# A change to a kernel

A Trainium2 kernel in raw Bass. Each change is traced through the code before it is run; then its result is given, and at the end why.

## The inputs

From the reference program:

~~~python
kernel_name = 'mk_decoder_postln_d1_seqx_r8_d9b96c'
~~~

The reference program's inputs, by name, type and shape:

~~~text
x: float32 [1, 1024, 128]
ctx_1024: float32 [1, 6404, 128]
L0_attn_U: float32 [128, 32]
L0_xattn_Wq: float32 [128, 128]
L0_xattn_bq: float32 [128]
L0_xattn_Wk: float32 [128, 128]
L0_xattn_bk: float32 [128]
L0_xattn_Wv: float32 [128, 128]
L0_xattn_bv: float32 [128]
L0_xattn_Wo: float32 [128, 128]
L0_xattn_bo: float32 [128]
L0_ffn_clip_x: float32 [1]
L0_ffn_clip_down: float32 [1]
L0_ffn_w_gate: float32 [352, 128]
L0_ffn_w_up: float32 [352, 128]
L0_ffn_w_down: float32 [128, 352]
~~~

## The kernel

This version passes the check below. Parts that the changes do not touch are left out, as marked.

~~~python
from contextlib import ExitStack
import concourse.bass as bass
from concourse import mybir
F32 = mybir.dt.float32
BF16 = mybir.dt.bfloat16
I32 = mybir.dt.int32
ALU = mybir.AluOpType
ACT = mybir.ActivationFunctionType
AX = mybir.AxisListType
P = 128
D = 128
R = 32
T = 1024
TQ = T // P
HQ = 512
S = 6404
NT = -(-S // P)
LAST = S - (NT - 1) * P
CT = 3
NC = NT // CT
CK = CT * P
H = 16
DH = D // H
G = 4
NG = H // G
KR = 96
BU = 3
BPC = CT * G // BU
NP = 4
AHEAD = 3
PHASES = NG * (T // HQ)
LAST_UNITS = (CT - 1) * G + 1
LAST_BPC = LAST_UNITS // BU
BPP = (NC - 1) * BPC + LAST_BPC
HALF = NG * BPP
BLOCKS = PHASES * BPP
I = 352
IT = -(-I // P)
ISPANS = [(P, 0, 2), (I - 2 * P, 2, 3)]
EPS = 1e-5
QMAX = 127.0
ROUND = 1.5 * 2.0 ** 23
SCORE_LIMIT = 60.0
SCALE = float(DH) ** -0.5
assert NT == NC * CT and BPC == NP and NC % 4 == 1 and LAST <= P // G
assert LAST_UNITS % BU == 0 and HALF % NP == 0 and BLOCKS % (2 * NP) == 0
def decoder_layer(nc, x, ctx_in, U, Wq, bq, Wk, bk, Wv, bv, Wo, bo, clip_x, clip_down,
                  w_gate, w_up, w_down, out, score_limit=SCORE_LIMIT):
    stack = ExitStack()
    with stack:
        def sb(name, shape, dt=F32):
            return stack.enter_context(nc.sbuf_tensor(name, shape, dt))
        def sem(name):
            return stack.enter_context(nc.semaphore(name))
        k_parts_dram = nc.dram_tensor("k_parts_dram", [NC, 3, P, CK], BF16, kind="Internal")
        q_parts_dram = nc.dram_tensor("q_parts_dram", [2, 3, P, HQ], BF16, kind="Internal")
        shift_dram = nc.dram_tensor("shift_dram", [2, NG, 3, G, HQ], BF16, kind="Internal")
        ps = stack.enter_context(nc.psum_tensor("ps", [P, 8, 512], F32))
        ACC = [6, 7]
# ... lines 60 to 95 left out
        x2 = sb("x2", [P, TQ, D])
        ctx_nat = sb("ctx_nat", [P, 4, CT, D])
        ctx_t = sb("ctx_t", [P, 2, CK])
        kf = sb("kf", [P, 2, CK])
# ... lines 100 to 113 left out
        v_op = sb("v_op", [P, 2, CT, G * (DH + 1)])
        probs = sb("probs", [P, NP, BU, 512])
# ... lines 116 to 162 left out
        k_loaded = [sem("k_loaded0"), sem("k_loaded1")]
        q_loaded = [sem("q_loaded0"), sem("q_loaded1")]
        v_staged = sem("v_staged")
        scores_done, probs_ready, values_done = sem("scores_done"), sem("probs_ready"), sem("values_done")
# ... lines 167 to 173 left out
            def __init__(self, engine, semaphore):
                self.engine, self.semaphore, self.count = engine, semaphore, 0
            def step(self, instruction):
                self.count += 1
                instruction.then_inc(self.semaphore, 1)
                self.engine.wait_ge(self.semaphore, self.count)
# ... lines 180 to 183 left out
        def row_bc(ap):
            v = ap.rearrange("(a n) -> a n", a=1)
            return bass.AP(v.tensor, v.offset, [[0, P], [1, ap.shape[0]]])
        block = stack.enter_context(nc.Block())
        def load_k(sp, slot, chunk, group, signal, counter, count):
            src = k_parts_dram[chunk, 0, group, :].rearrange("(d k) t -> d (k t)", k=G)
            offsets = [sp.snap(src.offset + a * (P * CK)) for a in range(3)]
            sp.wait_ge(counter, count)
            for a in range(3):
                sp.dma_start(k_op[32 * a:32 * a + 24, slot, :, :].rearrange("p k t -> p (k t)"),
                             bass.AP(src.tensor, offsets[a], [[0, 3]] + [list(v) for v in src.ap])
                             ).then_inc(signal, 16)
        def load_q(sp, slot, half, group_rows, group, signal, counter=None, count=None):
            src = q_parts_dram[half, 0, group_rows, :].rearrange("(d k) t -> d (k t)", k=G)
            src = bass.AP(src.tensor, sp.snap(src.offset), [[P * HQ, 3]] + [list(v) for v in src.ap])
            if counter is not None:
                sp.wait_ge(counter, count)
            for a in range(3):
                sp.dma_start(q_op[32 * a:32 * a + 24, slot, :, :].rearrange("p k t -> p (k t)"),
                             src).then_inc(signal, 16)
            sp.dma_start(q_op[24:27, slot, :, :].rearrange("p k t -> p (k t)"),
                         shift_dram[half, group].rearrange("j k t -> j (k t)")).then_inc(signal, 16)
        def general_shift_sp(sp):
            with sp.Fori(0, 2) as half:
# ... lines 208 to 219 left out
        def general_shift_dve(dve):
            with dve.Fori(0, 2 * NG) as n:
                dve.memset(row_max[:], -3.0e38).then_inc(g_max_taken, 1)
                with dve.Fori(0, NC) as c:
                    for k in range(G):
                        dve.wait_ge(g_scores_done, n * (NC * G) + c * G + (k + 2))
                        dve.wait_ge(g_max_taken, n * (2 * NC * G + 1) + c * (2 * G) + (2 * k + 1))
                        dve.tensor_reduce(chunk_max[:, :, k], ps[:, 0:4, 0:CK], AX.X, ALU.max
                                          ).then_inc(g_max_taken, 1)
                        dve.wait_ge(g_max_taken, n * (2 * NC * G + 1) + c * (2 * G) + (2 * k + 2))
                        dve.tensor_tensor(row_max[:, :, k], row_max[:, :, k], chunk_max[:, :, k],
                                          ALU.max).then_inc(g_max_taken, 1)
                dve.wait_ge(g_turned, n + 2)
                dve.tensor_scalar(shift_f[:, 0, :], ps[0:16, 4, 0:P], -1.0, None, ALU.mult
                                  ).then_inc(g_shift_step, 1)
                dve.wait_ge(g_shift_step, 5 * n + 1)
                dve.tensor_copy(shift_parts[:, 0, :], shift_f[:, 0, :]).then_inc(g_shift_step, 1)
                dve.wait_ge(g_shift_step, 5 * n + 2)
                dve.tensor_tensor(shift_f[:, 1, :], shift_f[:, 0, :], shift_parts[:, 0, :],
                                  ALU.subtract).then_inc(g_shift_step, 1)
                dve.wait_ge(g_shift_step, 5 * n + 3)
                dve.tensor_copy(shift_parts[:, 1, :], shift_f[:, 1, :]).then_inc(g_shift_step, 1)
                dve.wait_ge(g_shift_step, 5 * n + 4)
                dve.tensor_tensor(shift_parts[:, 2, :], shift_f[:, 1, :], shift_parts[:, 1, :],
                                  ALU.subtract).then_inc(g_shift_step, 1)
                dve.wait_ge(shift_written, 48 * n + 48)
# ... lines 246 to 262 left out
        def _(sp):
            sp.dma_start(x_nat[:], x_rows).then_inc(x_loaded, 16)
            def load_ctx(c0, k):
                sp.dma_start(ctx_nat[:, k % 4], ctx_rows[:, bass.ds((c0 + k) * CT, CT), :]
                             ).then_inc(ctx_loaded[k % 4], 16)
            def store_k(c0, k):
                sp.wait_ge(k_parts_ready, c0 + (k + 1))
                sp.dma_start(k_parts_dram[c0 + k].rearrange("a p t -> p a t"), k_parts[:, k % 4]
                             ).then_inc(k_parts_written[k % 4], 16)
# ... lines 272 to 283 left out
            sp.dma_start(w_dn[:], w_down).then_inc(ffn_w_loaded, 16)
            for j, clip in enumerate((clip_x, clip_down)):
                sp.dma_start(clips[:, j:j + 1], row_bc(clip)).then_inc(ffn_w_loaded, 16)
            sp.dma_start(wo_sb[:], Wo).then_inc(wo_loaded, 16)
# ... lines 288 to 295 left out
            sp.wait_ge(ctx_turned, last - 3)
            sp.dma_start(ctx_nat[:, 0, 0:CT - 1], ctx_rows[:, last * CT:last * CT + CT - 1, :]
                         ).then_inc(ctx_loaded[0], 16)
            tail = ctx_flat[S - P // G:S, :]
            sp.dma_start(ctx_nat[:, 0, CT - 1],
                         bass.AP(tail.tensor, tail.offset, [[0, G]] + [list(v) for v in tail.ap])
                         ).then_inc(ctx_loaded[0], 16)
# ... lines 303 to 313 left out
            for a in range(3):
                src = k_parts_dram[0, a, 0:32, :].rearrange("(d k) t -> d (k t)", k=G)
                sp.dma_start(k_op[32 * a:32 * a + 24, 0, :, :].rearrange("p k t -> p (k t)"),
                             bass.AP(src.tensor, src.offset, [[0, 3]] + [list(v) for v in src.ap])
                             ).then_inc(k_loaded[0], 16)
            for c in range(NC - 5, NC - 2):
                store_k(c - c % 4, c % 4)
# ... lines 321 to 323 left out
            for c in range(NC - 2, NC):
                store_k(c - c % 4, c % 4)
            for slot in range(4):
                sp.wait_ge(k_parts_written[slot], 16 * len(range(slot, NC, 4)))
            sp.wait_ge(flag_ready, 1)
            with sp.If(sp.value_load(flag[0:1, 0:1]) > 0):
                general_shift_sp(sp)
                sp.wait_ge(shift_written, 48 * 2 * NG)
                load_q(sp, 0, 0, slice(0, 32), 0, g_q_loaded, g_turned, 2 * NG + 1)
            with sp.Fori(0, 2) as half:
                for ph in range(NG):
                    f0 = half * HALF + ph * BPP
                    even = ph % 2
                    def load(slot, before, chunk, group):
                        load_k(sp, slot, chunk, slice(32 * group, 32 * group + 32), k_loaded[slot],
                               scores_done, before + (AHEAD + 2))
                    with sp.Fori(0, NC // 2) as r:
                        load(1 - even, f0 + r * (2 * BPC), r * 2 + 1, ph)
                        load(even, f0 + r * (2 * BPC) + BPC, r * 2 + 2, ph)
                    if ph < NG - 1:
                        load_q(sp, 1 - even, half, slice(32 * ph + 32, 32 * ph + 64), ph + 1,
                               q_loaded[1 - even])
                    else:
                        with sp.If(half < 1):
                            load_q(sp, 1 - even, 1, slice(0, 32), 0, q_loaded[1 - even])
                    load(1 - even, f0 + (NC - 1) * BPC, 0, (ph + 1) % NG)
            sp.wait_ge(k_loaded[0], 48 * (4 * NC + 1))
            sp.wait_ge(dve_tail, TAIL_OUT)
            sp.dma_start(out_rows, res[:]).then_inc(out_written, 16)
            sp.wait_ge(out_written, 16)
        @block.gpsimd
        def _(pool):
            chain = Chain(pool, pool_step)
# ... lines 357 to 368 left out
            for w, turned in ((wk_sb, wk_turned), (wq_sb, wq_turned), (bias_rows, bias_turned)):
                pool.wait_ge(w_loaded, W_LOADS)
                pool.tensor_copy(turned[:].rearrange("p (g d k) -> p g d k", g=NG, k=G),
                                 w[:].rearrange("p (g k d) -> p g d k", g=NG, k=G)
                                 ).then_inc(w_turned, 1)
            def third_part(c0, k):
                pool.wait_ge(k_mid_ready, c0 + (k + 1))
                pool.tensor_tensor(k_parts[:, k % 4, 2, :], kr[:, k % 4, :], k_parts[:, k % 4, 1, :],
                                   ALU.subtract).then_inc(k_parts_ready, 1)
            for k in range(4):
                third_part(0, k)
            chain.step(pool.affine_select(out=last_rows[:], in_=last_rows[:], compare_op=ALU.is_ge,
                                          fill=0.0, base=LAST - P // G, pattern=[[-(P // G), G]],
                                          channel_multiplier=1))
            chain.step(pool.affine_select(out=last_rows[:], in_=last_rows[:], compare_op=ALU.is_ge,
                                          fill=0.0, base=P // G - 1, pattern=[[P // G, G]],
                                          channel_multiplier=-1))
            pool.memset(zeros_bf[:], 0.0)
            pool.memset(v_all[:, :, :, DH:DH + 1], 1.0)
            chain.step(pool.memset(k_op[:], 1.0))
            pool.memset(q_op[:], 0.0).then_inc(consts_ready, 1)
            pool.tensor_copy(ident_bf[:], ident[:])
            pool.memset(ones_row[:], 1.0)
            pool.memset(ones_sq[:], 1.0)
            pool.memset(v_op[:, 1], 1.0)
            pool.memset(probs[:, 2:4], 1.0).then_inc(probs_ready, 2)
            for k in range(4):
                third_part(4, k)
            with pool.Fori(2, NC // 4) as r:
                for k in range(4):
                    third_part(r * 4, k)
            third_part(NC - 1, 0)
            pool.wait_ge(wo_loaded, 32)
            pool.wait_ge(dve_setup, V_X1)
            pool.tensor_tensor(
                x1_bo[:], x1[:],
                bass.AP(bo_bc[:].tensor, bo_bc[:].offset, [list(bo_bc[:].ap[0]), [0, TQ], [1, D]]),
                ALU.add).then_inc(x1_bo_ready, 1)
        @block.scalar
        def _(act):
            chain = Chain(act, act_step)
# ... lines 410 to 417 left out
            act.activation(y_sq[:], y_rhs[0:R, :], ACT.Square).then_inc(act_setup, 1)
            def turn_ctx(c0, k, first):
                act.wait_ge(ctx_turned, c0 + (k + 1))
                if not (first and k < 2):
                    act.wait_ge(v_projected, c0 + (k - 1))
                act.activation(ctx_t[:, k % 2, :], ps[:, k % 2, 0:CK], ACT.Copy).then_inc(ctx_t_ready, 1)
            def whole(c0, k, first):
                act.wait_ge(k_projected, c0 + (k + 1))
                if not (first and k < 2):
                    act.wait_ge(k_r_ready, c0 + (k - 1))
                act.activation(kf[:, k % 2, :], ps[:, 2 + k % 2, 0:CK], ACT.Identity,
                               bias=bias_cols[:, 0:1]).then_inc(kf_ready, 1)
            def first_part(c0, k, first):
                if not first:
                    act.wait_ge(k_parts_written[k % 4], c0 * 4 + 16 * (k // 4))
                act.wait_ge(kf_ready, c0 + (k + 1))
                act.activation(k_parts[:, k % 4, 0, :], kf[:, k % 2, :], ACT.Copy
                               ).then_inc(k_hi_ready, 1)
            def second_part(c0, k):
                act.wait_ge(k_r_ready, c0 + (k + 1))
                act.activation(k_parts[:, k % 4, 1, :], kr[:, k % 4, :], ACT.Copy
                               ).then_inc(k_mid_ready, 1)
            def prepare(c0, k, first, fresh):
                if not fresh or k >= 1:
                    if first and k == 1:
                        act.wait_ge(dve_setup, V_BIAS)
                    whole(c0, k - 1, first)
                turn_ctx(c0, k, first)
                if not fresh or k >= 1:
                    first_part(c0, k - 1, first)
                if not fresh or k >= 3:
                    second_part(c0, k - 3)
# ... lines 450 to 465 left out
            act.activation(o_t[:], ps[:, 4:6, :], ACT.Copy).then_inc(act_setup, 1)
            prepare(4, 0, False, True)
            prepare(4, 1, False, True)
            act.wait_ge(dve_setup, V_VAR)
            act.activation(rstd[:], mean_var[:, :, 1], ACT.Sqrt, bias=eps_col[:]).then_inc(act_setup, 1)
            prepare(4, 2, False, True)
            act.wait_ge(pe_setup, SETUP_X1T)
            act.activation(x_t[:], ps[:, 6:8, :], ACT.Copy).then_inc(act_setup, 1)
            prepare(4, 3, False, True)
            for half in range(2):
                act.wait_ge(pe_setup, SETUP_Q + half)
                chain.step(act.activation(qf[:, half, :], ps[:, 6 + half, :], ACT.Identity,
                                          bias=bias_cols[:, 1:2]))
                act.activation(q_parts[:, half, 0, :], qf[:, half, :], ACT.Copy).then_inc(act_setup, 1)
            with act.Fori(2, NC // 4) as r:
                for k in range(4):
                    prepare(r * 4, k, False, False)
            prepare(NC - 1, 0, False, False)
            whole(NC - 1, 0, False)
            second_part(NC - 1, -2)
            first_part(NC - 1, 0, False)
            second_part(NC - 1, -1)
            second_part(NC - 1, 0)
            act.preload_act_table(ACT.Exp)
            act.wait_ge(k_parts_ready, NC)
            with act.Fori(0, BLOCKS // (2 * NP)) as r:
                for s in range(2 * NP):
                    act.wait_ge(scores_done, r * (2 * NP) + (s + 3 + AHEAD))
                    act.activation(probs[:, s % NP], ps[:, 3 * (s % 2):3 * (s % 2) + 3, :], ACT.Exp,
                                   scale=SCALE).then_inc(probs_ready, 1)
            act.wait_ge(pe_tail, TAIL_ATT_T)
            act.activation(o_t[:], ps[:, 0:2, :], ACT.Copy).then_inc(act_tail, 1)
            act.wait_ge(dve_tail, TAIL_VAR2)
            act.activation(rstd[:], mean_var[:, :, 1], ACT.Sqrt, bias=eps_col[:]).then_inc(act_tail, 1)
            for rows, a, b in ISPANS:
                for i in range(a, b):
                    act.wait_ge(pe_tail, TAIL_GU + i)
                    act.wait_ge(dve_tail, TAIL_XQ)
                    bank = 4 * (i % 2)
                    act.activation(silu[0:rows, i, :], ps[0:rows, bank:bank + 2, :], ACT.Silu,
                                   scale=gu_s[0:rows, 0, i:i + 1]).then_inc(act_tail, 1)
            act.wait_ge(dve_tail, TAIL_VAR3)
            act.activation(rstd[:], mean_var[:, :, 1], ACT.Sqrt, bias=eps_col[:]).then_inc(act_tail, 1)
        def moments(dve, chain, source):
            for j in range(TQ - 1):
                dve.bn_stats(stats[:, j, :], source[:, j, :])
            chain.step(dve.bn_stats(stats[:, TQ - 1, :], source[:, TQ - 1, :]))
            for j in range(TQ - 1):
                dve.bn_aggr(mean_var[:, j, :], stats[:, j, :])
            return dve.bn_aggr(mean_var[:, TQ - 1, :], stats[:, TQ - 1, :])
        def normalise(dve, chain, target, source):
            chain.step(dve.reciprocal(rstd[:], rstd[:]))
            for j in range(TQ):
                last = dve.tensor_scalar(target[:, j, :], source[:, j, :], mean_var[:, j, 0:1],
                                         rstd[:, j:j + 1], ALU.subtract, ALU.mult)
            return last
        @block.vector
        def _(dve):
            chain = Chain(dve, dve_step)
# ... lines 525 to 533 left out
            dve.memset(att_rden[:], 1.0).then_inc(acc_free, 1)
            def split(c0, k, first):
                kk = k % 2
                dve.wait_ge(v_projected, c0 + (k + 1))
                dve.tensor_tensor(
                    v_all[:, bass.ds((c0 + k) * CT, CT), :, 0:DH],
                    ps[:, 4 + kk, 0:CK].rearrange("p (j h d) -> p j h d", j=CT, d=DH),
                    bass.AP(bv_bc[:].tensor, bv_bc[:].offset,
                            [list(bv_bc[:].ap[0]), [0, CT], [DH, H], [1, DH]]),
                    ALU.add).then_inc(v_ready, 1)
                dve.wait_ge(k_hi_ready, c0 + (k + 1))
                if not first:
                    dve.wait_ge(k_parts_ready, c0 + (k - 3))
                dve.tensor_reduce(k_abs[:, bass.ds(c0 + k, 1)], kf[:, kk, :], AX.X, ALU.max,
# ... lines 548 to 560 left out
            def ffn_weights():
# ... lines 562 to 567 left out
                for rows, a, b in ISPANS:
                    dve.tensor_scalar(w_gu_scale[0:rows, :, a:b], w_gu_max[0:rows, :, a:b], 1.0 / QMAX,
                                      None, ALU.mult)
                chain.step(dve.tensor_scalar(w_dn_s[:, 1:2], w_dn_s[:, 0:1], 1.0 / QMAX, None, ALU.mult))
                for rows, a, b in ISPANS:
                    dve.reciprocal(w_gu_inv[0:rows, :, a:b], w_gu_scale[0:rows, :, a:b])
# ... lines 574 to 577 left out
                for w, inv, _ in each:
                    last = dve.tensor_scalar(w, w, inv, QMAX, ALU.mult, ALU.min)
                chain.step(last)
                for w, _, _ in each:
                    last = dve.tensor_scalar(w, w, -QMAX - 1.0, ROUND, ALU.max, ALU.add)
                chain.step(last)
                for w, _, q in each:
                    last = dve.tensor_scalar(q, w, ROUND, None, ALU.subtract)
                dve.tensor_scalar(dn_diag[:], ident[:], w_dn_s[:, 1:2], None, ALU.mult)
                chain.step(last)
            ffn_weights()
# ... lines 589 to 600 left out
            last.then_inc(dve_setup, 1)
            split(4, 0, False)
            dve.wait_ge(act_setup, ACT_STD1)
            last = normalise(dve, chain, x1, res)
            last.then_inc(dve_setup, 1)
            split(4, 1, False)
            split(4, 2, False)
            for half in range(2):
                dve.wait_ge(act_setup, ACT_Q + half)
# ... lines 610 to 616 left out
            dve.wait_ge(act_setup, ACT_SIG)
            chain.step(dve.tensor_scalar(sig[:], sig[:], 1.0, None, ALU.add))
            chain.step(dve.reciprocal(sig[:], sig[:]))
            chain.step(dve.tensor_scalar(sig[:], sig[:], 1.0 / QMAX, None, ALU.mult))
            split(4, 3, False)
            with dve.Fori(2, NC // 4) as r:
                for k in range(4):
                    split(r * 4, k, False)
            split(NC - 1, 0, False)
            dve.wait_ge(k_r_ready, NC)
            dve.wait_ge(v_ready, NC)
            dve.tensor_reduce(kq_max[:, 0:1], k_abs[:], AX.X, ALU.max)
            chain.step(dve.tensor_reduce(kq_max[:, 1:2], q_abs[:], AX.X, ALU.max))
            dve.tensor_tensor(kq_max[:, 2:3], kq_max[:, 0:1], kq_max[:, 1:2], ALU.mult
                              ).then_inc(dve_setup, 1)
            dve.wait_ge(pe_setup, SETUP_BOUND)
            chain.step(dve.tensor_reduce(bound[:, 0:H],
                                         ps[0:1, 1, 0:D].rearrange("p (g d k) -> p g k d", d=DH, k=G),
                                         AX.X, ALU.add))
            chain.step(dve.tensor_reduce(bound[:, H:H + 1], bound[:, 0:H], AX.X, ALU.max))
            dve.tensor_scalar(flag[:], bound[:, H:H + 1], score_limit / SCALE, None, ALU.is_gt
                              ).then_inc(flag_ready, 1)
            dve.wait_ge(flag_ready, 1)
            with dve.If(dve.value_load(flag[0:1, 0:1]) > 0):
                general_shift_dve(dve)
            def stage(slot, before, tile, head):
                dve.wait_ge(values_done, before + (AHEAD + 2))
                dve.tensor_copy(
                    v_op[:, slot].rearrange("p j (h d) -> p j h d", h=G),
                    v_all[:, bass.ds(tile, CT), head:head + G, :]).then_inc(v_staged, 1)
            def copy_acc(parity, blk):
                dve.wait_ge(values_done, blk + (AHEAD + 2))
                dve.tensor_copy(acc_sb[:], ps[:, ACC[parity], :]).then_inc(acc_copied, 1)
            def divide_acc(slot, parity, count):
                dve.wait_ge(acc_turned, count)
                turned = ps[:, ACC[parity], :].rearrange("p (j k d) -> p j k d", j=4, k=G)
                dve.reciprocal(att_rden[:], turned[:, :, :, DH]).then_inc(acc_copied, 1)
                dve.wait_ge(acc_copied, 2 * count)
                rden = att_rden[:].rearrange("p j k -> p (j k)")
                dve.tensor_tensor(
                    att[:, :, bass.ds(slot, 1)].rearrange("p j o k d -> p j (o k) d"),
                    turned[:, :, :, 0:DH],
                    bass.AP(rden.tensor, rden.offset, [list(rden.ap[0]), [G, 4], [1, G], [0, DH]]),
                    ALU.mult).then_inc(acc_free, 1)
            dve.tensor_tensor(v_all[:, NT - 1].rearrange("p (g k) d -> p g k d", k=G),
                              v_all[:, NT - 1].rearrange("p (g k) d -> p g k d", k=G),
                              bass.AP(last_rows[:].tensor, last_rows[:].offset,
                                      [list(last_rows[:].ap[0]), [0, NG], [1, G], [0, DH + 1]]),
                              ALU.mult).then_inc(v_ready, 1)
            dve.wait_ge(v_ready, NC + 1)
            with dve.Fori(0, 2) as half:
                for ph in range(NG):
                    f0 = half * HALF + ph * BPP
                    even, head = ph % 2, ph * G
                    stage(even, f0 - LAST_BPC, 0, head)
                    copy_acc(1 - even, f0)
                    stage(1 - even, f0, CT, head)
                    divide_acc(half * NG + ph, 1 - even, half * NG + (ph + 1))
                    with dve.Fori(1, NC // 2) as r:
                        c = r * 2
                        stage(even, f0 + c * BPC - BPC, c * CT, head)
                        stage(1 - even, f0 + c * BPC, c * CT + CT, head)
                    stage(even, f0 + (NC - 2) * BPC, (NC - 1) * CT, head)
            copy_acc(1, BLOCKS)
            divide_acc(PHASES, 1, PHASES + 1)
            dve.wait_ge(x1_bo_ready, 1)
            for b in range(2):
                dve.wait_ge(pe_tail, TAIL_WO + b)
                last = dve.tensor_tensor(res[:, 4 * b:4 * b + 4, :].rearrange("p j d -> p (j d)"),
                                         ps[:, WO_BANKS[b], :],
                                         x1_bo[:, 4 * b:4 * b + 4, :].rearrange("p j d -> p (j d)"),
                                         ALU.add)
            chain.step(last)
            last = moments(dve, chain, res)
            last.then_inc(dve_tail, 1)
            dve.wait_ge(pe_tail, TAIL_DN_BC)
            dve.tensor_copy(dn_bc[:], ps[:, 4, 0:D]).then_inc(dve_tail, 1)
            dve.wait_ge(pe_tail, TAIL_W_T)
            wt = ps[:, 5, :].bitcast(BF16)
# ... lines 696 to 704 left out
            dve.wait_ge(dve_tail, TAIL_X2)
            def global_scale(column, signal):
                dve.wait_ge(pe_tail, signal)
                dve.tensor_reduce(gmax_row[:, column:column + 1], ps[0:1, 2, 0:P], AX.X, ALU.max
                                  ).then_inc(dve_tail, 1)
                dve.wait_ge(pe_tail, signal + 1)
                chain.step(dve.tensor_scalar(act_s[:, 2 * column:2 * column + 1], ps[:, 2, P:P + 1],
                                             sig[:, column:column + 1], None, ALU.mult))
                chain.step(dve.reciprocal(act_s[:, 2 * column + 1:2 * column + 2],
                                          act_s[:, 2 * column:2 * column + 1]))
# ... lines 715 to 717 left out
            dve.tensor_scalar(x2_t, ps[:, 0:2, :].rearrange("p b t -> p (b t)"), act_s[:, 1:2], QMAX,
                              ALU.mult, ALU.min)
            for rows, a, b in ISPANS:
                last = dve.tensor_scalar(gu_s[0:rows, :, a:b], w_gu_scale[0:rows, :, a:b],
                                         act_s[0:rows, 0:1], None, ALU.mult)
            chain.step(last)
            chain.step(dve.tensor_scalar(x2_t, x2_t, -QMAX - 1.0, ROUND, ALU.max, ALU.add))
            dve.tensor_scalar(xq_t[:], x2_t, ROUND, None, ALU.subtract).then_inc(dve_tail, 1)
            for rows, a, b in ISPANS:
                for i in range(a, b):
# ... lines 728 to 739 left out
            for rows, a, b in ISPANS:
                hv = h_f[0:rows, a:b, :].rearrange("p k t -> p (k t)")
                chain.step(dve.tensor_scalar(hv, hv, act_s[0:rows, 3:4], QMAX, ALU.mult, ALU.min))
                chain.step(dve.tensor_scalar(hv, hv, -QMAX - 1.0, ROUND, ALU.max, ALU.add))
                dve.tensor_scalar(hq[0:rows, a:b, :].rearrange("p k t -> p (k t)"), hv, ROUND, None,
                                  ALU.subtract).then_inc(dve_tail, 1)
            for b in range(2):
# ... lines 747 to 760 left out
        def _(pe):
# ... lines 762 to 773 left out
            pe.transpose(ps[:, 5, 0:2], bias_turned[:], ident[0:2, 0:2]).then_inc(pe_setup, 1)
            def turn(c0, k, first):
                pe.wait_ge(ctx_loaded[k % 4], c0 * 4 + 16)
                if not (first and k < 2):
                    pe.wait_ge(ctx_t_ready, c0 + (k - 1))
                for j in range(CT):
                    last = pe.transpose(ps[:, k % 2, P * j:P * j + P], ctx_nat[:, k % 4, j, :], ident[:])
                last.then_inc(ctx_turned, 1)
            def project(c0, k, first):
                pe.wait_ge(ctx_t_ready, c0 + (k + 1))
                if not (first and k < 2):
                    pe.wait_ge(kf_ready, c0 + (k - 1))
                    pe.wait_ge(v_ready, c0 + (k - 1))
                pe.matmul(ps[:, 2 + k % 2, 0:CK], wk_turned[:], ctx_t[:, k % 2, :],
                          start=True, stop=True).then_inc(k_projected, 1)
                for j in range(CT):
                    last = pe.matmul(ps[:, 4 + k % 2, P * j:P * j + P],
                                     ctx_t[:, k % 2, P * j:P * j + P], wv_sb[:], start=True, stop=True)
                last.then_inc(v_projected, 1)
            def prepare(c0, k):
                turn(c0, k, False)
                project(c0, k - 1, False)
            turn(0, 0, True)
            turn(0, 1, True)
            project(0, 0, True)
            turn(0, 2, True)
            pe.wait_ge(act_setup, 1)
            pe.wait_ge(dve_setup, V_YL)
# ... lines 802 to 805 left out
            project(0, 1, True)
            turn(0, 3, True)
            pe.wait_ge(dve_setup, V_NROW)
            for j in range(TQ):
# ... lines 810 to 814 left out
            def attend(j):
                pe.wait_ge(attn_e_ready, j + 1)
                for b in range(2):
                    last = pe.matmul(ps[:, 4 + b, :], x_nat[:, j, :], attn_e[:, j, HQ * b:HQ * b + HQ],
                                     start=(j == 0), stop=(j == TQ - 1), skip_group_check=True)
                if j == TQ - 1:
                    last.then_inc(attn_o_done, 1)
# ... lines 822 to 839 left out
            last.then_inc(pe_setup, 1)
            turn(4, 0, False)
            prepare(4, 1)
            prepare(4, 2)
            pe.wait_ge(dve_setup, V_X1)
            for j in range(TQ):
                last = pe.transpose(ps[:, 6 + j // 4, P * (j % 4):P * (j % 4) + P], x1[:, j, :], ident[:])
            last.then_inc(pe_setup, 1)
            prepare(4, 3)
            pe.wait_ge(act_setup, ACT_X1T)
            for half in range(2):
                pe.matmul(ps[:, 6 + half, :], wq_turned[:], x_t[:, HQ * half:HQ * half + HQ],
                          start=True, stop=True).then_inc(pe_setup, 1)
            with pe.Fori(2, NC // 4) as r:
                for k in range(4):
                    prepare(r * 4, k)
            pe.wait_ge(act_setup, ACT_Q + 1)
            pe.wait_ge(consts_ready, 1)
            for parity, (signal, ahead) in enumerate(((values_done, AHEAD), (scores_done, AHEAD + 2))):
                pe.matmul(ps[:, ACC[parity], :], zeros_bf[:, 0:P], zeros_bf[:], start=True, stop=True,
                          skip_group_check=True).then_inc(signal, ahead)
            pe.wait_ge(ctx_loaded[0], 16 * (NC // 4) + 32)
            pe.wait_ge(ctx_t_ready, NC - 2)
            for j in range(CT):
                last = pe.transpose(ps[:, 0, P * j:P * j + P], ctx_nat[:, 0, j, :], ident[:])
            last.then_inc(ctx_turned, 1)
            project(NC - 1, -1, False)
            project(NC - 1, 0, False)
            pe.wait_ge(dve_setup, V_KQ)
            pe.transpose(ps[0:1, 1, 0:P], kq_max[:, 2:3], ident[:]).then_inc(pe_setup, 1)
            pe.wait_ge(flag_ready, 1)
            with pe.If(pe.value_load(flag[0:1, 0:1]) > 0):
                general_shift_pe(pe)
                pe.wait_ge(g_q_loaded, 64 * (2 * NG + 1))
            pe.wait_ge(v_ready, NC)
            pe.wait_ge(kf_ready, NC)
            def scores(slot, q, ph, last_chunk, s):
                for u in range(BU):
                    bank = BU * ((ph + s) % 2) + u
                    j, k = divmod(s * BU + u, G)
                    if last_chunk and j == CT - 1:
                        for k in range(G):
                            a = P // G * k
                            last = pe.matmul(ps[a:a + P // G, bank, :],
                                             k_op[0:KR, slot, k, P * j + a:P * j + a + P // G],
                                             q_op[0:KR, q, k, :], start=True, stop=True,
                                             skip_group_check=True)
                    else:
                        last = pe.matmul(ps[:, bank, :], k_op[0:KR, slot, k, P * j:P * j + P],
                                         q_op[0:KR, q, k, :], start=True, stop=True)
                last.then_inc(scores_done, 1)
            def values(slot, parity, block, last_chunk, s, first_chunk=False):
                for u in range(BU):
                    j, k = divmod(s * BU + u, G)
                    for k in range(G) if last_chunk and j == CT - 1 else (k,):
                        last = pe.matmul(ps[32 * k:32 * k + DH + 1, ACC[parity], :],
                                         v_op[:, slot, j, (DH + 1) * k:(DH + 1) * (k + 1)],
                                         probs[:, block % NP, u, :], start=first_chunk and j == 0,
                                         stop=True, skip_group_check=True)
                last.then_inc(values_done, 1)
            def chunk(ph, odd, f, v_count, next_k, new_phase=False, last_chunk=False, phase_count=None):
                slot, q = (ph + odd) % 2, ph % 2
                blocks = LAST_BPC if last_chunk else BPC
                for s in range(blocks):
                    pe.wait_ge(probs_ready, f + (s + 1))
                    scores(slot, q, ph, last_chunk, s)
                    if s == 2:
                        pe.wait_ge(v_staged, v_count)
                        if new_phase:
                            pe.wait_ge(acc_free, phase_count)
                    if s == blocks - 1:
                        pe.wait_ge(k_loaded[1 - slot], next_k)
                    block = ph * BPP + s - 2
                    if s >= 2:
                        values(slot, q, block, last_chunk, s - 2, new_phase)
                    elif new_phase:
                        values(1 - slot, 1 - q, block, True, LAST_BPC + s - 2)
                    else:
                        values(1 - slot, q, block, False, BPC + s - 2)
                if new_phase:
                    turn_acc(1 - q, phase_count)
            def turn_acc(parity, count):
                pe.wait_ge(acc_copied, 2 * count - 1)
                for j in range(4):
                    last = pe.transpose(ps[:, ACC[parity], P * j:P * j + P], acc_sb[:, P * j:P * j + P],
                                        ident[:])
                last.then_inc(acc_turned, 1)
            pe.wait_ge(k_loaded[0], 48)
            with pe.Fori(0, 2) as half:
                for ph in range(NG):
                    f0 = half * HALF + ph * BPP
                    def loads(m):
                        return half * (2 * 48 * NC) + (m // 2 + 1) * 48
                    m0 = ph * NC
                    v0 = half * (NG * NC) + m0
                    pe.wait_ge(q_loaded[ph % 2], half * 128 + (64 * (ph // 2) + 64))
                    chunk(ph, 0, f0, v0 + 1, loads(m0 + 1), new_phase=True,
                          phase_count=half * NG + (ph + 1))
                    with pe.Fori(0, NC // 4 - 1) as i:
                        for c in range(1, 5):
                            chunk(ph, c % 2, f0 + i * (4 * BPC) + c * BPC, v0 + i * 4 + (c + 1),
                                  i * 96 + loads(m0 + c + 1))
                    for c in range(NC - 4, NC):
                        chunk(ph, c % 2, f0 + c * BPC, v0 + (c + 1), loads(m0 + c + 1),
                              last_chunk=c == NC - 1)
            for s in range(2):
                pe.wait_ge(probs_ready, BLOCKS + 1 + s)
                values((PHASES * NC - 1) % 2, 1, BLOCKS + s - 2, True, LAST_BPC + s - 2)
            turn_acc(1, PHASES + 1)
            pe.wait_ge(acc_free, PHASES + 2)
            for j in range(TQ):
                half, st = divmod(j, 4)
                last = pe.transpose(ps[:, half, P * st:P * st + P],
                                    att[:, st, 1 + 4 * half:5 + 4 * half].rearrange("p g k d -> p (g k d)"),
                                    ident[:])
            last.then_inc(pe_tail, 1)
            pe.wait_ge(act_tail, 1)
            for j in range(TQ):
                last = pe.matmul(ps[:, WO_BANKS[j // 4], P * (j % 4):P * (j % 4) + P],
                                 o_t[:, P * j:P * j + P], wo_sb[:], start=True, stop=True)
                if j % 4 == 3:
                    last.then_inc(pe_tail, 1)
            pe.matmul(ps[:, 4, 0:D], ones_sq[:], dn_diag[:], start=True, stop=True).then_inc(pe_tail, 1)
# ... lines 963 to 975 left out
            for j in range(TQ):
                pe.transpose(ps[:, j // 4, P * (j % 4):P * (j % 4) + P], x2[:, j, :], ident[:])
            def spread_max(column, at, first):
                pe.wait_ge(dve_tail, at)
                pe.transpose(ps[0:1, 2, 0:P], gmax[:, column:column + 1], ident[:]).then_inc(pe_tail, 1)
                pe.wait_ge(dve_tail, at + 1)
                pe.matmul(ps[:, 2, P:P + 1], ones_row[:], gmax_row[:, first:first + 1], start=True,
                          stop=True).then_inc(pe_tail, 1)
            spread_max(0, TAIL_GM2, 0)
# ... lines 985 to 1005 left out
W_LOADS = 16 * 6
FFN_LOADS = 16 * 7
SETUP_XT, SETUP_YT, SETUP_BIAS, SETUP_NROW, SETUP_NCOL, SETUP_OT, SETUP_X1T = 1, 2, 3, 4, 5, 6, 7
SETUP_Q = 8
SETUP_BOUND = 10
# ... lines 1011 to 1013 left out
WO_BANKS = [6, 2]
TAIL_VAR2, TAIL_X2, TAIL_GM2, TAIL_XQ = 1, 7, 8, 10
TAIL_GU_FREE = 10
TAIL_GM3, TAIL_HQ, TAIL_VAR3, TAIL_OUT = 14, 17, 18, 19
ACT_STD2, ACT_SILU, ACT_STD3 = 2, 3, 6
_INS = ['x', 'ctx_1024', 'L0_attn_U', 'L0_xattn_Wq', 'L0_xattn_bq', 'L0_xattn_Wk', 'L0_xattn_bk',
        'L0_xattn_Wv', 'L0_xattn_bv', 'L0_xattn_Wo', 'L0_xattn_bo', 'L0_ffn_clip_x',
        'L0_ffn_clip_down', 'L0_ffn_w_gate', 'L0_ffn_w_up', 'L0_ffn_w_down']
def kernel(**inputs):
# ... lines 1023 to 1028 left out
    for name in _INS:
        a = _np.ascontiguousarray(inputs[name])
        arrays[f"in_{name}_dram"] = a
        args.append(nc.dram_tensor(f"in_{name}_dram", a.shape, _mybir.dt.from_np(a.dtype),
                                   kind="ExternalInput").ap())
    args.append(nc.dram_tensor("out_0_dram", (1, T, D), F32, kind="ExternalOutput").ap())
# ... lines 1035 to 1038 left out
~~~

## The check

Each version is built for the chip and then run in the instruction-level simulator with its race detector on. The run must end, and the outputs must be finite and agree with the reference within bounds. A version can fail by a data race, a semaphore race, a deadlock, NaN or inf, wrong values, a read of memory that it has not written, or a refusal by the build. The simulator fills memory that was never written with NaN and refuses most reads of bytes that still belong to an earlier tile.

## Change 1, to the kernel above

~~~diff
--- before.py
+++ after.py
@@ -27,7 +27,7 @@
 BU = 3
 BPC = CT * G // BU
 NP = 4
-AHEAD = 3
+AHEAD = 5
 PHASES = NG * (T // HQ)
 LAST_UNITS = (CT - 1) * G + 1
 LAST_BPC = LAST_UNITS // BU
@@ -336,7 +336,7 @@
                     even = ph % 2
                     def load(slot, before, chunk, group):
                         load_k(sp, slot, chunk, slice(32 * group, 32 * group + 32), k_loaded[slot],
-                               scores_done, before + (AHEAD + 2))
+                               scores_done, before + AHEAD)
                     with sp.Fori(0, NC // 2) as r:
                         load(1 - even, f0 + r * (2 * BPC), r * 2 + 1, ph)
                         load(even, f0 + r * (2 * BPC) + BPC, r * 2 + 2, ph)
@@ -391,7 +391,7 @@
             pool.memset(ones_row[:], 1.0)
             pool.memset(ones_sq[:], 1.0)
             pool.memset(v_op[:, 1], 1.0)
-            pool.memset(probs[:, 2:4], 1.0).then_inc(probs_ready, 2)
+            pool.memset(probs[:, 1:4], 1.0).then_inc(probs_ready, 2)
             for k in range(4):
                 third_part(4, k)
             with pool.Fori(2, NC // 4) as r:
@@ -490,7 +490,7 @@
             act.wait_ge(k_parts_ready, NC)
             with act.Fori(0, BLOCKS // (2 * NP)) as r:
                 for s in range(2 * NP):
-                    act.wait_ge(scores_done, r * (2 * NP) + (s + 3 + AHEAD))
+                    act.wait_ge(scores_done, r * (2 * NP) + (s + 1 + AHEAD))
                     act.activation(probs[:, s % NP], ps[:, 3 * (s % 2):3 * (s % 2) + 3, :], ACT.Exp,
                                    scale=SCALE).then_inc(probs_ready, 1)
             act.wait_ge(pe_tail, TAIL_ATT_T)
@@ -639,13 +639,13 @@
             dve.wait_ge(flag_ready, 1)
             with dve.If(dve.value_load(flag[0:1, 0:1]) > 0):
                 general_shift_dve(dve)
-            def stage(slot, before, tile, head):
-                dve.wait_ge(values_done, before + (AHEAD + 2))
+            def stage(slot, m, tile, head):
+                dve.wait_ge(values_done, m * CT + 1)
                 dve.tensor_copy(
                     v_op[:, slot].rearrange("p j (h d) -> p j h d", h=G),
                     v_all[:, bass.ds(tile, CT), head:head + G, :]).then_inc(v_staged, 1)
-            def copy_acc(parity, blk):
-                dve.wait_ge(values_done, blk + (AHEAD + 2))
+            def copy_acc(parity, m):
+                dve.wait_ge(values_done, m * CT + (CT + 1))
                 dve.tensor_copy(acc_sb[:], ps[:, ACC[parity], :]).then_inc(acc_copied, 1)
             def divide_acc(slot, parity, count):
                 dve.wait_ge(acc_turned, count)
@@ -666,18 +666,17 @@
             dve.wait_ge(v_ready, NC + 1)
             with dve.Fori(0, 2) as half:
                 for ph in range(NG):
-                    f0 = half * HALF + ph * BPP
+                    m = half * (NG * NC) + ph * NC
                     even, head = ph % 2, ph * G
-                    stage(even, f0 - LAST_BPC, 0, head)
-                    copy_acc(1 - even, f0)
-                    stage(1 - even, f0, CT, head)
+                    stage(even, m, 0, head)
+                    copy_acc(1 - even, m)
+                    stage(1 - even, m + 1, CT, head)
                     divide_acc(half * NG + ph, 1 - even, half * NG + (ph + 1))
                     with dve.Fori(1, NC // 2) as r:
-                        c = r * 2
-                        stage(even, f0 + c * BPC - BPC, c * CT, head)
-                        stage(1 - even, f0 + c * BPC, c * CT + CT, head)
-                    stage(even, f0 + (NC - 2) * BPC, (NC - 1) * CT, head)
-            copy_acc(1, BLOCKS)
+                        stage(even, m + r * 2, r * (2 * CT), head)
+                        stage(1 - even, m + r * 2 + 1, r * (2 * CT) + CT, head)
+                    stage(even, m + (NC - 1), (NC - 1) * CT, head)
+            copy_acc(1, PHASES * NC)
             divide_acc(PHASES, 1, PHASES + 1)
             dve.wait_ge(x1_bo_ready, 1)
             for b in range(2):
@@ -855,7 +854,7 @@
                     prepare(r * 4, k)
             pe.wait_ge(act_setup, ACT_Q + 1)
             pe.wait_ge(consts_ready, 1)
-            for parity, (signal, ahead) in enumerate(((values_done, AHEAD), (scores_done, AHEAD + 2))):
+            for parity, (signal, ahead) in enumerate(((values_done, 1), (scores_done, AHEAD))):
                 pe.matmul(ps[:, ACC[parity], :], zeros_bf[:, 0:P], zeros_bf[:], start=True, stop=True,
                           skip_group_check=True).then_inc(signal, ahead)
             pe.wait_ge(ctx_loaded[0], 16 * (NC // 4) + 32)
@@ -888,36 +887,35 @@
                         last = pe.matmul(ps[:, bank, :], k_op[0:KR, slot, k, P * j:P * j + P],
                                          q_op[0:KR, q, k, :], start=True, stop=True)
                 last.then_inc(scores_done, 1)
-            def values(slot, parity, block, last_chunk, s, first_chunk=False):
-                for u in range(BU):
-                    j, k = divmod(s * BU + u, G)
-                    for k in range(G) if last_chunk and j == CT - 1 else (k,):
-                        last = pe.matmul(ps[32 * k:32 * k + DH + 1, ACC[parity], :],
-                                         v_op[:, slot, j, (DH + 1) * k:(DH + 1) * (k + 1)],
-                                         probs[:, block % NP, u, :], start=first_chunk and j == 0,
-                                         stop=True, skip_group_check=True)
+            def values(slot, ph, j, last_chunk, first=False):
+                for k in range(G):
+                    block, u = divmod(j * G + (0 if last_chunk and j == CT - 1 else k), BU)
+                    last = pe.matmul(ps[32 * k:32 * k + DH + 1, ACC[ph % 2], :],
+                                     v_op[:, slot, j, (DH + 1) * k:(DH + 1) * (k + 1)],
+                                     probs[:, (ph * BPP + block) % NP, u, :], start=first, stop=True,
+                                     skip_group_check=True)
                 last.then_inc(values_done, 1)
-            def chunk(ph, odd, f, v_count, next_k, new_phase=False, last_chunk=False, phase_count=None):
+            def chunk(ph, odd, f, v_count, next_k, new_phase=False, last_chunk=False, phase_count=None,
+                      turn=False):
                 slot, q = (ph + odd) % 2, ph % 2
-                blocks = LAST_BPC if last_chunk else BPC
-                for s in range(blocks):
+                for s in range(LAST_BPC if last_chunk else BPC):
                     pe.wait_ge(probs_ready, f + (s + 1))
                     scores(slot, q, ph, last_chunk, s)
                     if s == 2:
+                        pe.wait_ge(k_loaded[1 - slot], next_k)
+                        if last_chunk:
+                            pe.wait_ge(v_staged, v_count)
+                    if s == 3:
                         pe.wait_ge(v_staged, v_count)
                         if new_phase:
                             pe.wait_ge(acc_free, phase_count)
-                    if s == blocks - 1:
-                        pe.wait_ge(k_loaded[1 - slot], next_k)
-                    block = ph * BPP + s - 2
-                    if s >= 2:
-                        values(slot, q, block, last_chunk, s - 2, new_phase)
+                        values(slot, ph, 0, False, first=new_phase)
                     elif new_phase:
-                        values(1 - slot, 1 - q, block, True, LAST_BPC + s - 2)
-                    else:
-                        values(1 - slot, q, block, False, BPC + s - 2)
-                if new_phase:
-                    turn_acc(1 - q, phase_count)
+                        values(1 - slot, (ph - 1) % NG, s, True)
+                    elif s < 2:
+                        values(1 - slot, ph, s + 1, False)
+                    elif turn:
+                        turn_acc(1 - q, phase_count)
             def turn_acc(parity, count):
                 pe.wait_ge(acc_copied, 2 * count - 1)
                 for j in range(4):
@@ -935,16 +933,18 @@
                     pe.wait_ge(q_loaded[ph % 2], half * 128 + (64 * (ph // 2) + 64))
                     chunk(ph, 0, f0, v0 + 1, loads(m0 + 1), new_phase=True,
                           phase_count=half * NG + (ph + 1))
+                    chunk(ph, 1, f0 + BPC, v0 + 2, loads(m0 + 2), turn=True,
+                          phase_count=half * NG + (ph + 1))
                     with pe.Fori(0, NC // 4 - 1) as i:
-                        for c in range(1, 5):
+                        for c in range(2, 6):
                             chunk(ph, c % 2, f0 + i * (4 * BPC) + c * BPC, v0 + i * 4 + (c + 1),
                                   i * 96 + loads(m0 + c + 1))
-                    for c in range(NC - 4, NC):
+                    for c in range(NC - 3, NC):
                         chunk(ph, c % 2, f0 + c * BPC, v0 + (c + 1), loads(m0 + c + 1),
                               last_chunk=c == NC - 1)
-            for s in range(2):
-                pe.wait_ge(probs_ready, BLOCKS + 1 + s)
-                values((PHASES * NC - 1) % 2, 1, BLOCKS + s - 2, True, LAST_BPC + s - 2)
+            for j in range(CT):
+                pe.wait_ge(probs_ready, BLOCKS + min(j + 1, 2))
+                values((PHASES * NC - 1) % 2, NG - 1, j, True)
             turn_acc(1, PHASES + 1)
             pe.wait_ge(acc_free, PHASES + 2)
             for j in range(TQ):
~~~

### Trace

1. Hunks in order.
 - `AHEAD` 3 to 5.
 - SP `load` waits `before + AHEAD` on `scores_done`; touches `k_op`.
 - Pool memset covers `probs[:, 1:4]`.
 - ACT waits `s + 1 + AHEAD` on `scores_done` before writing `probs`.
 - DVE `stage` and `copy_acc` take a chunk number and wait on `values_done` in units of `CT`; `v_op`, `acc_sb`, banks 6 and 7.
 - The DVE phase loop uses `m` in place of `f0`.
 - The zero matmuls increment `values_done` by 1 and `scores_done` by 5.
 - PE `values` runs per 128-row tile; `chunk` moves waits and the turn.
 - PE phase loop peels chunk 1; the epilogue runs three tiles.

2. Constants. NT = 51, LAST = 4, NC = 17, BPC = 4, LAST_BPC = 3, BPP = 67, HALF = 268, BLOCKS = 536, PHASES = 8. `general_shift_sp`, `general_shift_pe` and parts of `kernel`, `split` and `ffn_weights` are left out. The printed shift lines use their own `g_` semaphores.

3. Does the new `AHEAD` shift the score counts? The seed was AHEAD+2 = 5 and is AHEAD = 5. After block g, `scores_done` = g+6. ACT waited s+3+3 = s+6 and now waits s+1+5 = s+6. SP waited before+5 and still does, so `before - 1` is the last block whose scores must be finished. All three values are unchanged.

4. Are the probabilities ready when read? PE at block g waits `probs_ready` g+1; the memset gives 2, so exponentials through g-2 are finished. Tile 0 holds units 0-3 (blocks 0,1), tile 1 units 4-7 (blocks 1,2), tile 2 units 8-11 (blocks 2,3). For a chunk at F: tile 0 runs at s=3 with F+1 ready; tile 1 at the next chunk's s=0 with F+2 ready; tile 2 at s=1 with F+3 ready. Each is exactly enough.

5. Could ACT overwrite a slot before PE reads it? Exp F+4 reuses block F and waits for scores F+4, issued after tile 0. Exp F+5 reuses F+1, and tile 1 is issued before scores F+5. Exps F+6 and F+7 reuse F+2 and F+3, and tile 2 precedes scores F+6. The Trainium skill, in its TensorE page, states that MATMULs start and complete in program order, so the later score increment covers the earlier value matmuls.

6. The three-block last chunk starts at L, and the new phase at L+3. Its s=0 reads tile 0 with L+1 ready, s=1 reads tile 1 with L+2 ready, s=2 reads tile 2 (only unit 8, block 2, for every k). Exp L+4 follows scores at new s=1, after tile 0. Exp L+5 follows scores s=2, after tile 1. Exp L+6 follows scores s=3, after tile 2. The gap at normal s=2 is filled by tile 2 here, so no slot is hit early.

7. Slot indices. Chunk starts inside a phase are multiples of 4, so `(ph * BPP + block) % NP` equals the global slot. At the half change `(ph - 1) % NG` is 3, 3*67 = 201, slot base 1; 268 is a multiple of 4, so this also matches real data in half 1.

8. First trip: does PE read unwritten memory? Junk values use base 1: tile 0 reads slots 1,2; tile 1 reads 2,3; tile 2 reads slot 3. The memset 1:4 covers them. `v_op` slot 1 is memset before it on Pool. Exp 1 writes slot 1 after scores 1, behind junk tile 0; exps 2 and 3 follow tiles 1 and 2. The junk lands in ACC[1], filled by the zero matmul beforehand.

9. `values_done`: seed 1, junk brings 4, chunk M complete gives 3M+7. `stage` for chunk m waits 3m+1, which is chunk m-2 complete, the former holder of that `v_op` slot. m=0 waits 1 and writes slot 0; m=1 waits 4, after junk reads slot 1. Mid-phase, r=3 stages chunks 6 and 7 from tiles 18 and 21. r runs 1..7, chunks 2..15, then chunk 16. `copy_acc` waits 3m+4, chunk m-1 complete. The last is 136*3+4 = 412, and PE produces 1+3+408 = 412.

10. Is each staged tile waited for? Ordinary chunks wait `v_staged` at s=3 before tile 0. The last chunk has no s=3, but `if last_chunk: pe.wait_ge(v_staged, v_count)` at s=2 precedes its reads in the next phase. Those use `1 - slot`: new slot (ph+1)%2, so ph%2, which is chunk 16's slot.

11. Accumulator. Tile 0 of a phase uses `start=first` for four k, each in its own quadrant, once; later tiles accumulate. Before it, `acc_free` >= P+1 covers divides 0..P-1, including the one that read this bank. DVE copies the other bank, so PE writes and DVE reads do not share one. The turn now sits at chunk 1 s=2, after `acc_copied` 2P+1; no value matmul targets bank 1-q until the next phase, guarded by `acc_free`.

12. Does the later turn form a cycle? DVE runs stage(m), copy, stage(m+1), divide, stage(m+2). Stage m needs chunk m-2. Copy and stage m+1 need 3m+4, reached by chunk 0's s=2. PE then passes chunk 0's s=3 (count m+1), turns at chunk 1 s=2, passes s=3 with count m+2 already given, and DVE divides. Stage m+2 needs 3m+7, given at chunk 1 s=1, and is needed only at chunk 2 s=3. No cycle appears.

13. Moved `k_loaded` wait: at s=2 of chunk c it asks for chunk c+1, whose load waits only for chunk c-1's scores. That is already satisfied. The next load into that slot follows chunk c+1's scores, hence follows this wait, so increments of two loads cannot mix.

14. PE chunk list: 0, 1, three trips of 2..5 giving 2..13, then 14, 15, 16. `i * 96` is two 48-count loads per slot. Half 0's last asks loads(68) = 35*48 = 1680; half 1's first load reaches 34*48+48 = 1680. The last value is 3312 = 48*69, as SP awaits.

15. Epilogue: waits 537, 538, 538. L = 533; 537 means exp 534 finished, enough for tile 0; 538 means exp 535. Slot 135%2 = 1 and ACC[1] match phase 3, chunk 16. `turn_acc(1, 9)` waits 17 copies, and `acc_free` reaches 10.

16. Weighing: no fault found in the printed lines. The riskiest new access is the late read of block F+1 by tile 1 while ACT may reuse its slot; it closes with `act.wait_ge(scores_done, r * (2 * NP) + (s + 1 + AHEAD))` together with in-order matmul completion. The forecast is a pass.

Verdict before the run: it passes the check (chance of passing: 90 in 100).

### Result

The version passed the check.

## Why change 1 passed

A near version failed with a data race:

~~~text
RaceCondition: Single-core race (core 0)
READ(v_op) without proper synchronization with prior op WRITE(v_op) which is DVE instruction #162, but this READ is only synchronized with DVE instructions through #161.
Prior Instruction I-1439 : DVE TensorCopy wait:S[values_done]>=R[DVE_tmp_1436] out=[dt.float32@v_op_set:[[216, 128], [1, 108]]] in=[dt.float32@v_all_set+6912:[[7344, 128], [144, 3], [1, 36]]]  update:S[v_staged]++1
Current Instruction I-2620 :  PE Matmult out=[dt.float32@ps_set+3072:[[4096, 9], [1, 512]]] in=[dt.float32@probs_set:[[6144, 128], [1, 512]], dt.float32@v_op_set:[[216, 128], [1, 9]]] start_tensor_calc=False stop_tensor_calc=True tile_size=(128, 32) tile_position=(0, 0) 
~~~

From that version to this one:

~~~diff
--- before.py
+++ after.py
@@ -904,4 +904,6 @@
                     if s == 2:
                         pe.wait_ge(k_loaded[1 - slot], next_k)
+                        if last_chunk:
+                            pe.wait_ge(v_staged, v_count)
                     if s == 3:
                         pe.wait_ge(v_staged, v_count)
~~~

The fragile place is the three-block last chunk of each phase. `chunk` now waits for `v_staged` at `if s == 3:`, but that chunk runs `for s in range(LAST_BPC ...)`, s = 0, 1, 2, so this wait never executes there. Its tiles are consumed in the next phase at s = 0, 1 and 2 by `values(1 - slot, (ph - 1) % NG, s, True)`, before that phase's own s = 3 wait. `if last_chunk: pe.wait_ge(v_staged, v_count)` at s = 2 supplies the missing order.

The near version differs only by those two lines. Its message names DVE #162 writing `v_op` slot 0 from `v_all_set+6912`. As 6912 = 48 * 144, this is `stage(even, m + (NC - 1), (NC - 1) * CT, head)` with head 0. The PE read goes to `ps_set+3072`, bank 6, with `probs` slot 0: phase 0's last chunk, tile 0, k = 0. PE was ordered only through #161.

The rule comes from the message and code: a cross-engine read needs a wait covering that write. The older kernel waited at s = 2 of every chunk, last one included. Slot reuse also holds: `stage` waits 3m + 1, exactly chunk m - 2 complete, and ACT's s + 6 keeps each `probs` slot until PE has read it.

The trace in hindsight. The forecast was right. Step 10 decided it, finding the `last_chunk` wait the near version lacks. Three small statements are false. Step 2: "The printed shift lines use their own `g_` semaphores"; they also wait on `shift_written`. Step 12: "count m+2 already given"; the turn waits for `copy_acc`, and `stage(m+1)` comes after that copy, so the count may still be pending. No cycle results, since `stage(m+1)` waits for 3m+4, met by chunk 0's s = 2. Step 15: "waits 17 copies"; `acc_copied` also counts each reciprocal in `divide_acc`, so 17 is nine copies and eight reciprocals. The other recounted values hold: 412, 1680, 3312, 537 and 538. The pass settles the simulated order of the traced waits; chip behaviour was not run. The bodies of the shift functions on SP and PE are left out, so step 2 leaves them open.

To carry over. When a wait moves to a later step of an unrolled loop, check each shortened variant of that loop: if it never reaches the step, its data needs a wait of its own before the deferred reads.
